# A change to a kernel

A Trainium2 kernel in raw Bass. Each change is traced through the code before it is run; then its result is given, and at the end why.

## The inputs

From the reference program:

~~~python
kernel_name = 'mk_hybrid_d1_jaxref_r8_52f1ac'
~~~

The reference program's inputs, by name, type and shape:

~~~text
L0_attn_a_x: float32 [1, 2048, 256]
L0_attn_a_Wq: float32 [256, 256]
L0_attn_a_bq: float32 [256]
L0_attn_a_Wk: float32 [64, 256]
L0_attn_a_bk: float32 [64]
L0_attn_a_Wv: float32 [64, 256]
L0_attn_a_bv: float32 [64]
L0_attn_a_Wo: float32 [256, 256]
L0_attn_a_bo: float32 [256]
L0_attn_b_Wq: float32 [256, 256]
L0_attn_b_Wk: float32 [256, 256]
L0_attn_b_Wv: float32 [256, 256]
L0_attn_b_Wo: float32 [256, 256]
L0_ffn_gate_W_packed: int32 [2048, 128]
L0_ffn_gate_scales: float32 [2048, 8]
L0_ffn_up_W_packed: int32 [2048, 128]
L0_ffn_up_scales: float32 [2048, 8]
L0_ffn_down_W_packed: int32 [256, 1024]
L0_ffn_down_scales: float32 [256, 64]
~~~

## The kernel

This version passes the check below. Parts that the changes do not touch are left out, as marked.

~~~python
from contextlib import ExitStack
import numpy as np
import concourse.bass as bass
from concourse import mybir
F32 = mybir.dt.float32
F32R = mybir.dt.float32r
I32 = mybir.dt.int32
BF16 = mybir.dt.bfloat16
ALU = mybir.AluOpType
ACT = mybir.ActivationFunctionType
AX = mybir.AxisListType
P = 128
S = 2048
D = 256
NB = S // P
KC = D // P
TW = 512
NT = S // TW
BT = TW // P
HD = 16
NHEAD = 16
GH = 4
NG = NHEAD // GH
QROWS = 3 * HD
HALF = 64
MAXROW = HALF - 1
MASKED = -1.0e30
F = 2048
NF = F // P
# ... lines 30 to 32 left out
VC = 32
WCH = 6 * P
class Tools:
    phases = 0
    whole = None
    def __init__(self, nc, ctx):
        self.nc, self.ctx = nc, ctx
        Tools.phases += 1
        self.at = Tools.phases
    def sb(self, name, shape, dt=F32):
        return self.ctx.enter_context(self.nc.sbuf_tensor(f"{name}_{self.at}", shape, dt))
    def ps(self, name, shape, dt=F32):
        return self.ctx.enter_context(self.nc.psum_tensor(f"{name}_{self.at}", shape, dt))
    def sem(self, name):
        return Tools.whole.enter_context(self.nc.semaphore(f"{name}_{self.at}"))
ONE = 1
# ... lines 49 to 57 stand in the diff
    pe.matmul(out, lh, rl, start=False, stop=False)
    return pe.matmul(out, lh, rh, start=False, stop=stop)
class Carve:
    def __init__(self, plain, rounded):
        self.regions, self.at = {False: plain, True: rounded}, {False: 0, True: 0}
    def take(self, shape, dt=F32):
        n, kind = 1, dt == F32R
        for d in shape:
            n *= d
        part = self.regions[kind][:, self.at[kind]:self.at[kind] + n]
        self.at[kind] += n
        if dt == I32:
            part = part.bitcast(dt)
        names = "abcd"[:len(shape)]
        sizes = {k: d for k, d in zip(names, shape)}
        return part if len(shape) == 1 else part.rearrange(f"p ({' '.join(names)}) -> p {' '.join(names)}", **sizes)
class Dequant:
    def __init__(self, t, carve, io, per):
        self.io, self.per = io, per
        NI = 3 * P
        self.pk = [carve.take((NI,), I32) for _ in range(2)]
        self.mg, self.sg = (carve.take((NI, 2), I32) for _ in range(2))
        self.r1, self.r2, self.mf, self.sf = (carve.take((NI * 2,)) for _ in range(4))
# ... lines 81 to 87 stand in the diff
        if j >= 2:
            sp.wait_ge(self.s_x, j - 1)
        for m, w in enumerate(("gate", "up")):
            sp.dma_start(self.pk[b][:, m * P:(m + 1) * P],
                         io[w].rearrange("(n p) k -> n p k", p=P)[bass.ds(n, 1), :, :].rearrange("o p k -> p (o k)")).then_inc(self.s_ld[b], 16)
        sp.dma_start(self.pk[b][:, 2 * P:3 * P].rearrange("p (h k) -> p h k", h=2),
                     io["down"].rearrange("(h p) k -> p h k", p=P)[:, :, bass.ds(n * 64, 64)]).then_inc(self.s_ld[b], 16)
    def unpack(self, dve, j):
# ... lines 96 to 101 left out
        op.then_inc(self.s_x, 1)
    def transpose(self, pe, j, part, out):
        pe.wait_ge(self.s_wv, j + 1)
        for c in range(3):
            at = (3 * part + c) * P
            last = pe.transpose(out[:, c * P:(c + 1) * P], self.wv[:, at:at + P], self.per["ident"][:, :])
        return last
# ... lines 109 to 115 stand in the diff
        for j in range(NF):
            n, b = j, j % 2
            done = [0]
            def step(op):
                op.then_inc(self.s_c, 1)
                done[0] += 1
                pool.wait_ge(self.s_c, n * CH + done[0])
# ... lines 123 to 139 left out
            pool.wait_ge(s_f, count(j))
            if j >= 2:
                pool.wait_ge(self.s_st[b], 16 * (j // 2))
            pool.tensor_copy(self.st[b][:, 0, :], self.wt[:, :]).then_inc(self.s_c, 1)
            pool.wait_ge(self.s_c, (n + 1) * CH)
            pool.tensor_tensor(self.st[b][:, 1, :], self.wt[:, :], self.st[b][:, 0, :].bitcast(F32),
                               ALU.subtract).then_inc(self.s_hl, 1)
# ... lines 147 to 158 stand in the diff
        self.sm = t.sb("ln_small", [P, 3, NB])
        self.s_c, self.s_xn, self.s_t, self.s_h, self.s_l = (t.sem(n) for n in ("ln_c", "ln_xn", "ln_t", "ln_h", "ln_l"))
    def stats(self, dve, tile):
        x, st, mv = self.per["x"], self.st, self.mv
        blocks = range(tile * BT, (tile + 1) * BT)
        done = tile * 14
        def chained(op, k):
            op.then_inc(self.s_c, 1)
            dve.wait_ge(self.s_c, done + k)
        for b in blocks:
            op = dve.bn_stats(st[:, b, :], x[:, b, :])
        chained(op, 1)
        for b in blocks:
            op = dve.bn_aggr(mv[:, b, :], st[:, b, :])
        chained(op, 2)
    def scales(self, dve, tile):
        mv, done = self.mv, tile * 14
        def chained(op, k):
            op.then_inc(self.s_c, 1)
            dve.wait_ge(self.s_c, done + k)
        c = slice(tile * BT, (tile + 1) * BT)
        ve, y, r = (self.sm[:, k, c] for k in range(3))
        chained(dve.tensor_scalar(ve, mv[:, c, 1], EPS, None, ALU.add), 3)
        chained(dve.tensor_scalar(r.bitcast(I32), ve.bitcast(I32), 1, None, ALU.logical_shift_right), 4)
        chained(dve.tensor_scalar(y.bitcast(I32), r.bitcast(I32), -1.0, float(0x5F375A00), ALU.mult, ALU.add), 5)
        for k in range(3):
            chained(dve.tensor_tensor(r, ve, y, ALU.mult), 6 + 3 * k)
            chained(dve.scalar_tensor_tensor(out=r, in0=r, scalar=-0.5, in1=y, op0=ALU.mult, op1=ALU.mult), 7 + 3 * k)
            chained(dve.scalar_tensor_tensor(out=y, in0=r, scalar=1.5, in1=y, op0=ALU.add, op1=ALU.mult), 8 + 3 * k)
    def norm(self, dve, tile):
        for b in range(BT):
            blk = tile * BT + b
            if tile:
                dve.wait_ge(self.s_t, blk - BT + 1)
            dve.tensor_scalar(self.xn[:, b, :], self.per["x"][:, blk, :], self.mv[:, blk, 0:1],
                              self.sm[:, 1, blk:blk + 1], ALU.subtract, ALU.mult).then_inc(self.s_xn, 1)
    def turn(self, pe, blk):
        pe.wait_ge(self.s_xn, blk + 1)
        n = len(self.slots)
        if blk >= n:
            pe.wait_ge(self.s_l, blk - n + 1)
        for k in range(KC):
# ... lines 201 to 207 stand in the diff
    def low(self, dve, blk):
# ... lines 209 to 216 stand in the diff
LEAD = 24
# ... lines 218 to 223 stand in the diff
    return [[("RL", t, f, 0)] for f in range(3)] if shared else [[("RL", t, f, a) for a in range(2)] for f in range(2)]
def attention_plan(extra):
    order = [(g, t) for g in range(NG) for t in (range(NT) if g % 2 == 0 else range(NT - 1, -1, -1))]
    pairs = [("M", g, t, qb, p, c) for g, t in order for qb in range(BT) for p in range(2) for c in range(t + 1)]
    first, ends, total = [], [], 0
# ... lines 229 to 232 left out
    def ahead(s):
# ... lines 234 to 236 left out
        for k in range(1, len(order) - 1):
            if first[k] <= s < first[k + 1] and (k < NT - 1 or k >= tail):
                start, end = ends[k] + (SLACK if k > 1 else 0), ends[k + 1] + SLACK
# ... lines 240 to 245 stand in the diff
    def pass_rows():
        for r in list(rows):
            r[1] -= 1
# ... lines 249 to 260 left out
    def opening(t, counts, beside=(), after_turn=()):
# ... lines 262 to 284 left out
    turned = {30: ("WL", 1), 36: ("W", 1), 42: ("WL", 2), 50: ("W", 2), 56: ("WL", 3), 64: ("W", 3)} if extra else {}
    late, due, s, step = [], [], 0, 0
    for g, t in order:
        for kb in range(BT * (t + 1)):
# ... lines 289 to 296 left out
            done = late.pop(0) if len(late) == LATE else None
            for h in range(GH):
                if done and h % 2 == 0:
                    at = done[2] - BT * done[1]
                    if at < 2 or h == (0 if at == BT - 1 else 2):
                        plan.append(("PV",) + done + (1 if at >= 2 else h // 2,))
# ... lines 303 to 315 stand in the diff
                    plan.append(x + (1 - h % 2,))
                    made += 1
                    if made % 2 == 0:
# ... lines 319 to 327 left out
            late.append((g, t, kb))
            step += 1
    for done in late:
# ... lines 331 to 337 stand in the diff
        self.shared = layer == "a"
        self.NKP = 1 if self.shared else 2
        self.VW = VC if self.shared else GH * VC
# ... lines 341 to 362 left out
class TileNorm:
    def __init__(self, t, per):
        self.per = per
# ... lines 366 to 368 left out
        self.s_c, self.s_xn = t.sem("ln_c"), t.sem("ln_xn")
# ... lines 370 to 374 left out
    def stats(self, dve, tile):
        x, st, mv = self.per["x"], self.st, self.mv
        blocks = range(tile * BT, (tile + 1) * BT)
        for b in blocks:
            op = dve.bn_stats(st[:, b, :], x[:, b, :])
        self.chained(dve, op)
        for b in blocks:
            op = dve.bn_aggr(mv[:, b, :], st[:, b, :])
        self.chained(dve, op)
    def scales(self, dve, tile, end):
        c = slice(tile * BT, end * BT)
        ve, y, r = (self.sm[:, k, c] for k in range(3))
        self.chained(dve, dve.tensor_scalar(ve, self.mv[:, c, 1], EPS, None, ALU.add))
        self.chained(dve, dve.tensor_scalar(r.bitcast(I32), ve.bitcast(I32), 1, None, ALU.logical_shift_right))
        self.chained(dve, dve.tensor_scalar(y.bitcast(I32), r.bitcast(I32), -1.0, float(0x5F375A00), ALU.mult, ALU.add))
        for k in range(3):
            self.chained(dve, dve.tensor_tensor(r, ve, y, ALU.mult))
            self.chained(dve, dve.scalar_tensor_tensor(out=r, in0=r, scalar=-0.5, in1=y, op0=ALU.mult, op1=ALU.mult))
            self.chained(dve, dve.scalar_tensor_tensor(out=y, in0=r, scalar=1.5, in1=y, op0=ALU.add, op1=ALU.mult))
    def norm(self, dve, out, blk):
        dve.tensor_scalar(out, self.per["x"][:, blk, :], self.mv[:, blk, 0:1],
                          self.sm[:, 1, blk:blk + 1], ALU.subtract, ALU.mult).then_inc(self.s_xn, 1)
def attention_block(nc, io, per, layer):
    rope = layer == "a"
    extra = rope
    with ExitStack() as ctx:
        t_ = Tools(nc, ctx)
        NPR = 4
# ... lines 403 to 411 stand in the diff
        shared, NKP = heads.shared, heads.NKP
        dq = Dequant(t_, late, io, per) if extra else None
        praw = t_.sb("probs", [P, NPR * GH * TW])
# ... lines 415 to 423 stand in the diff
        sel = early.take((4, P), F32R)
        vst = [early.take((BT, NV, VC)) for _ in range(2)]
# ... lines 426 to 436 left out
        ln = TileNorm(t_, per)
        ring = [t_.ps(f"ring{i}", [P, 2, TW]) for i in range(2)]
        ps_s = [t_.ps(f"ps_s{i}", [P, TW]) for i in range(NSB)]
        ps_o = t_.ps("ps_o", [P, TW])
# ... lines 441 to 447 stand in the diff
        s_row = [t_.sem(f"s_max_row{u}") for u in range(2)]
        s_h, s_hi, s_vz, s_v0 = (t_.sem(n) for n in ("s_high", "s_part_hi", "s_v_zero", "s_v_first"))
        s_out = [t_.sem(f"s_part_out{i}") for i in range(NST)]
        s_vd = [t_.sem(f"s_v_out{i}") for i in range(2)]
        if rope:
            s_m, s_id, s_wrot, s_add, s_lo = (t_.sem(n) for n in ("s_memset", "s_ident", "s_w_rot", "s_rope_sum", "s_part_lo"))
            s_wl = [t_.sem(f"s_w_in{i}") for i in range(2)]
            s_x = [t_.sem(f"s_x_in{i}") for i in range(NT)]
            s_bias, s_rope, s_later = t_.sem("s_bias_in"), t_.sem("s_rope_in"), t_.sem("s_scales_in")
            s_bs, s_ra = t_.sem("s_bias_sign"), t_.sem("s_rope_a")
        NF_T, N_OUT = 3 if rope else 2, 16 * 2
        order, plan = attention_plan(extra)
        rank = {x: k for k, x in enumerate(order)}
        def places(steps):
            return {y: n for n, y in enumerate(steps)}
        def second(y):
            return y[0] == "M" and (y[:6] in seen or seen.add(y[:6]))
# ... lines 465 to 474 stand in the diff
        half = [slice(HALF * h, HALF * (h + 1)) for h in range(2)]
        plain = [slice(HALF * h, HALF * h + MAXROW) for h in range(2)]
        shifted = half
        ident, above, below = per["half_ident"], per["above"], per["below"]
        w_groups = [(0, 3, 0), (3, 2, 3), (5, 4, 0), (9, 4, 4)]
        w_landed = [16 * 4, 16 * 2, 16 * 6, 16 * 10]
        def weights(g, part):
            first, n, at = w_groups[g]
            w = per["wt_a"] if first < 5 else per["wt_b"]
            return w[:, part, :, at * P:(at + n) * P].rearrange("p k (c n) -> p c k n", c=n)
        def weights_turned(g, slot):
            n = w_groups[g][1]
# ... lines 487 to 494 stand in the diff
            return slot[:, :, :].rearrange("p a n -> p (a n)")[:, b * VN:(b + 1) * VN]
        block = ctx.enter_context(nc.Block())
# ... lines 497 to 519 left out
        def _(sp):
# ... lines 521 to 542 left out
            def scratch(t, f):
# ... lines 544 to 548 left out
                for a, part in enumerate((hi, lo)):
                    if rope:
                        skip, count = (HD, 64) if f == 2 else (2 * HD, P)
# ... lines 552 to 557 left out
            for y in plan:
                if y[0] == "PJ":
                    scratch(y[1], y[2])
                elif y[0] == "VJ":
                    t = y[1]
                    sp.wait_ge(s_rd, ringed[y] + 1)
                    sp.dma_start(v_scr[t * BT:(t + 1) * BT, :, heads.VW:].rearrange("b p n -> p b n"),
# ... lines 565 to 572 stand in the diff
                elif y[0] == "LD":
                    _, g, k = y
                    if k == 0 and g == 1:
                        sp.wait_ge(heads.s_clr, heads.n_clear)
                        for t in range(NT):
                            written(sp, t)
                    elif k == 0:
# ... lines 580 to 585 stand in the diff
                    sp.wait_ge(s_e, scored[y] + 1)
# ... lines 587 to 594 stand in the diff
                n = ringed[y[:6]]
                if n >= 2:
                    pe.wait_ge(s_rd, n - 1)
                return ring[n % 2]
            def bank(y):
                n = scored[y]
                if n >= NSB:
# ... lines 602 to 608 stand in the diff
                for _ in range(n):
                    pe.matmul(out[:, 0:2 * P], ident[:, 0, :], ident[:, :, :].rearrange("p a n -> p (a n)"),
                              start=True, stop=True)
            beside = 0
            for y in plan:
                if y[0] == "F":
                    warm(y[1])
                elif y[0] == "FM":
                    beside = y[1]
# ... lines 618 to 720 left out
                elif y[0] == "PV":
                    _, g, t, kb, part = y
# ... lines 723 to 727 left out
                    for h in range(GH):
                        v = vg[g][:, kb, 0:VC] if shared else vg[g][:, kb, h * VC:(h + 1) * VC]
                        last = pe.matmul(ps_o[32 * h:32 * h + VC, c], v, pr[n % NPR][:, h, c],
# ... lines 731 to 736 stand in the diff
                    out = slot(y)
                    for b in range(BT):
                        last = pe.transpose(out[:, 0, b * P:(b + 1) * P], ot[:, b * P:(b + 1) * P], per["ident"][:, :])
                    last.then_inc(s_rf, 1)
        @block.scalar
        def _(act):
# ... lines 743 to 755 left out
                op.then_inc(s_wrot, 1)
            for y in plan:
# ... lines 758 to 763 stand in the diff
                    if rope and y[1] == 0:
                        rotated()
                elif y[0] == "PJ":
# ... lines 767 to 770 left out
                    if rope:
                        count = feats(y[2])[1]
# ... lines 773 to 812 left out
        def _(pool):
# ... lines 814 to 854 left out
                pool.tensor_tensor(pad[:, :], per["ident"][:, MAXROW:MAXROW + 1], per["ident"][:, P - 1:P], ALU.add).then_inc(s_pad, 1)
# ... lines 856 to 878 left out
            pool.wait_ge(s_rd, last_v)
            written(pool, NT - 2)
            written(pool, NT - 1)
            pool.wait_ge(s_e, laid_out(NT - 1))
            pool.wait_ge(s_v0, NT)
            heads.clear(pool, 1)
# ... lines 885 to 891 stand in the diff
                _, g, t, qb, p, c = y
                w = TW if c < t else (qb + 1) * P
                dve.tensor_reduce(mp[rank[y[1:3]] % 2][:, qb, 2 * p:2 * p + 2, c], ring[n % 2][:, :, 0:w], AX.X, ALU.max).then_inc(s_rd, 1)
# ... lines 895 to 929 left out
            for y in plan:
# ... lines 931 to 942 left out
                elif y[0] == "W":
                    dve.wait_ge(s_h, turned[y] + 1)
                    dve.tensor_tensor(weights(y[1], 1), weights_turned(y[1], ring[n % 2]), weights(y[1], 0).bitcast(F32),
                                      ALU.subtract).then_inc(s_rd, 1)
                elif y[0] == "TU":
# ... lines 948 to 953 stand in the diff
                    b = part_no(y) % NST
                    dve.wait_ge(s_hi, part_no(y) + 1)
                    dve.tensor_tensor(lo[b], ring[n % 2][:, :, :].rearrange("p a n -> p (a n)"), hi[b].bitcast(F32),
                                      ALU.subtract).then_inc(s_rd, 1)
# ... lines 958 to 974 left out
                elif y[0] == "M" and y in ends:
                    dve.wait_ge(s_rf, n + 1)
                    chunk_max(y[:6], n)
                    if y[3:6] == (BT - 1, 1, y[2]):
                        dve.wait_ge(s_rd, n + 1)
                        tile_max(y[1], y[2])
# ... lines 981 to 1041 stand in the diff
        t = Tools(nc, ctx)
        w = t.sb("w_mlp", [P, NF, 2, WCH], F32R)
        ps_g = [t.ps(f"ps_g{i}", [P, TW]) for i in range(2)]
        ps_u = [t.ps(f"ps_u{i}", [P, TW]) for i in range(2)]
        ps_d = t.ps("ps_d", [P, BT, D])
        ln = NormT(nc, t, per, [t.ps(f"ln_ps{i}", [P, KC, P]) for i in range(2)])
# ... lines 1048 to 1053 left out
        s_w = per["s_w"]
        s_gu, s_sq, s_arg, s_th, s_gl, s_i, s_ih, s_il, s_d, s_dx, s_out = (t.sem(n) for n in (
            "s_gu", "s_sq", "s_arg", "s_tanh", "s_gelu", "s_inter", "s_ih", "s_il", "s_down", "s_dx", "s_out"))
# ... lines 1057 to 1078 stand in the diff
                    pe.wait_ge(s_dx, ONE + i)
# ... lines 1080 to 1102 stand in the diff
                        down(i, n - LAG)
# ... lines 1104 to 1121 stand in the diff
                        act.wait_ge(s_th, ONE + i * NF + (n - 1))
                    act.activation(ta[n % 2][:, :], ps_g[n % 2][:, :], ACT.Square, scale=B ** 0.5).then_inc(s_sq, 1)
                for n in range(NF):
                    first(n)
                    act.wait_ge(s_arg, ONE + i * NF + (n + 1))
                    if not beside or n >= 2:
                        act.wait_ge(s_gl, ONE + i * NF + (n - 1))
                    act.activation(tb[n % 2][:, :], ta[n % 2][:, :], ACT.Tanh, scale=C).then_inc(s_th, 1)
                    if n:
                        third(i, n - 1)
# ... lines 1132 to 1165 stand in the diff
                    if not beside and n == LAG - 1:
                        add(i - 1)
                    dve.wait_ge(s_th, ONE + i * NF + (n + 1))
                    dve.scalar_tensor_tensor(out=tb[b][:, :], in0=tb[b][:, :], scalar=1.0, in1=ps_g[b][:, :],
                                             op0=ALU.add, op1=ALU.mult).then_inc(s_gl, 1)
                    dve.wait_ge(s_gl, ONE + i * NF + (n + 1))
                    if not beside or n >= 2:
                        dve.wait_ge(s_il, ONE + i * NF + (n - 1))
# ... lines 1174 to 1182 stand in the diff
        def _(pool):
            start_from_one(pool, [s_il])
            with pool.Fori(0, NT) as i:
                for n in range(NF):
                    pool.wait_ge(s_ih, ONE + i * NF + (n + 1))
                    pool.tensor_tensor(il[n % NI][:, :], ti[n % 2][:, :], ih[n % NI][:, :].bitcast(F32),
                                       ALU.subtract).then_inc(s_il, 1)
def attend(nc, io, per, layer):
# ... lines 1191 to 1197 stand in the diff
        Tools.whole = ctx
        t = Tools(nc, ctx)
# ... lines 1200 to 1205 stand in the diff
            "below": t.sb("mask_below", [P, 2, P], BF16),
            "q_scr": nc.dram_tensor("q_scr", (2, NHEAD * HD, S), F32, kind="Internal").ap(),
            "k_scr": nc.dram_tensor("k_scr", (2, NHEAD * HD, S), F32, kind="Internal").ap(),
# ... lines 1209 to 1215 stand in the diff
            per.update(wt_a=e.sb("w_t_a", [P, 2, KC, 5 * P], F32R), bo=e.sb("bo", [P, D]),
                       scales=e.sb("scales", [P, NF, 24]), consts=e.sb("consts", [P, 2]))
            attend(nc, io, per, "a")
# ... lines 1219 to 1233 left out
def kernel(**inputs):
# ... lines 1235 to 1237 left out
    arrays, io = {}, {}
    for key, a in [(k, inputs[n]) for k, n in _NAMES.items()] + list(shape_constants().items()):
        a = np.ascontiguousarray(a)
        arrays[f"in_{key}"] = a
        io[key] = nc.dram_tensor(f"in_{key}", a.shape, mybir.dt.from_np(a.dtype), kind="ExternalInput").ap()
# ... lines 1243 to 1246 left out
~~~

## The check

Each version is built for the chip and then run in the instruction-level simulator with its race detector on. The run must end, and the outputs must be finite and agree with the reference within bounds. A version can fail by a data race, a semaphore race, a deadlock, NaN or inf, wrong values, a read of memory that it has not written, or a refusal by the build. The simulator fills memory that was never written with NaN and refuses most reads of bytes that still belong to an earlier tile.

## Change 1, to the kernel above

~~~diff
--- before.py
+++ after.py
@@ -49,9 +49,6 @@
 def start_from_one(eng, sems):
     for sem in sems:
         eng.sem_inc(sem, ONE)
-def hold(eng, per, sem, value):
-    eng.wait_ge(sem, ONE + value)
-    eng.sem_inc(per["held"], 1)
 def split3(pe, out, lhs, rhs, start, stop):
     (lh, ll), (rh, rl) = lhs, rhs
     pe.matmul(out, ll, rh, start=start, stop=False)
@@ -81,7 +78,7 @@
         self.wv, self.wt = (carve.take((2 * NI,)) for _ in range(2))
         self.st = [carve.take((2, WCH), F32R) for _ in range(2)]
         self.s_ld = [t.sem(f"s_dq_ld{i}") for i in range(2)]
-        self.s_st = [t.sem(f"s_dq_st{i}") for i in range(2)]
+        self.s_st = per["s_st"] = [t.sem(f"s_dq_st{i}") for i in range(2)]
         self.s_x, self.s_c, self.s_wv, self.s_hl = (t.sem(n) for n in ("s_dq_x", "s_dq_c", "s_dq_wv", "s_dq_hl"))
     def load(self, sp, j):
         n, b, io = j, j % 2, self.io
@@ -109,7 +106,7 @@
     def fetch(self, act, j, part, src):
         act.wait_ge(self.s_hl, j)
         return act.activation(self.wt[:, part * WCH // 2:(part + 1) * WCH // 2], src[:, 0:WCH // 2], ACT.Copy)
-    def values(self, pool, s_f, count):
+    def values(self, pool, s_f, count, between):
         flat = lambda x: x[:, :, :].rearrange("p n k -> p (n k)")
         r1, r2, mf, sf = self.r1[:, :], self.r2[:, :], self.mf[:, :], self.sf[:, :]
         CH = 8
@@ -147,12 +144,11 @@
             pool.wait_ge(self.s_hl, n + 1)
             pool.dma_start(self.per["w_scr"][bass.ds(n, 1), :, :].rearrange("o p n -> p (o n)"),
                            self.st[b][:, :, :].bitcast(F32).rearrange("p a n -> p (a n)")).then_inc(self.s_st[b], 16)
-        for b in range(2):
-            pool.wait_ge(self.s_st[b], 16 * NF // 2)
+            between(j)
 class NormT:
     def __init__(self, nc, t, per, slots):
         self.nc, self.per, self.slots = nc, per, slots
-        self.xnt = t.sb("xnt", [P, 2, KC, S], F32R)
+        self.xnt = per["xnt"]
         self.xn = t.sb("xn", [P, BT, D])
         self.st = t.sb("ln_stats", [P, NB, 6])
         self.mv = t.sb("ln_meanvar", [P, NB, 2])
@@ -201,7 +197,7 @@
             op = pe.transpose(self.slots[blk % n][:, k, :], self.xn[:, blk % BT, k * P:(k + 1) * P], self.per["ident"][:, :])
         op.then_inc(self.s_t, 1)
     def part(self, hl, blk):
-        return self.xnt[:, hl, :, blk * P:(blk + 1) * P]
+        return self.xnt[:, hl, :, TW + blk * P:TW + (blk + 1) * P]
     def high(self, act, blk):
         act.wait_ge(self.s_t, blk + 1)
         act.activation(self.part(0, blk), self.slots[blk % len(self.slots)][:, :, :], ACT.Copy).then_inc(self.s_h, 1)
@@ -209,8 +205,8 @@
         dve.wait_ge(self.s_h, blk + 1)
         dve.tensor_tensor(self.part(1, blk), self.slots[blk % len(self.slots)][:, :, :], self.part(0, blk).bitcast(F32),
                           ALU.subtract).then_inc(self.s_l, 1)
-    def wait_tile(self, eng, tile):
-        eng.wait_ge(self.s_l, (tile + 1) * BT)
+    def wait_all(self, eng):
+        eng.wait_ge(self.s_l, NB - BT)
     def parts(self, k, cols):
         return self.xnt[:, 0, k, cols], self.xnt[:, 1, k, cols]
 SLACK = 14
@@ -218,6 +214,8 @@
 LOADS = 13
 WARM = {(0, 0): 8, (0, 1): 24}
 LATE = 2
+PRE = 2
+BO_AT = 4
 def projection(t, shared):
     return [("PJ", t, f) for f in range(3 if shared else 2)] + [("VJ", t)]
 def relayout(t, shared):
@@ -240,6 +238,9 @@
                 return min(total, start + (end - start) * (s - first[k]) // (first[k + 1] - first[k]))
         return min(total, max(e + SLACK - max(f - s, 0) for e, f in zip(ends, first)))
     plan, made, rows, turns = [], 0, [], []
+    def projected(t):
+        out = [("AT", t, 0), ("AT", t, 1), ("OP", t, 0), ("OP", t, 1)]
+        return out + [("MS", t), ("MN", t), ("MT", t)] if t == NT - 1 else out
     def after(x):
         if x[3:6] == (BT - 1, 1, x[2]):
             rows.append([("R", x[1], x[2]), 2 if x[1:3] == (0, 0) else 4])
@@ -303,13 +304,17 @@
                     if h:
                         pass_turns()
                     if h == 0 and at == BT - 1:
-                        turns.append([("O",) + done[:2], 3])
+                        turns.append([("O",) + done[:2], 3 if done[0] < NG - 1 else 1])
+                        if done[0] == NG - 1:
+                            turns += [[y, 2 + k] for k, y in enumerate(projected(done[1]))]
                 while rows and rows[0][0][1:] == (g, t):
                     pass_rows()
                 due += later.get(s, [])
                 if made % 2 == 0:
                     plan += due + [o for o, n in turns if n < 0]
                     due, turns = [], [o for o in turns if o[1] >= 0]
+                if (g, t, kb, h) == (NG - 1, NT - 2, 0, 0):
+                    plan += [("WP", n) for n in range(PRE)]
                 plan.append(("S", g, t, kb, h))
                 if made < ahead(s) or made % 2:
                     x = pairs[made // 2]
@@ -331,7 +336,9 @@
         for half in range(2):
             if half or done[2] - BT * done[1] < 2:
                 plan.append(("PV",) + done + (half,))
-    return order, plan + [o for o, _ in turns] + [("O",) + order[-1]]
+        plan += [o for o, _ in turns[:2]]
+        turns = turns[2:]
+    return order, plan + [o for o, _ in turns] + [("O",) + order[-1]] + projected(order[-1][1])
 class Heads:
     def __init__(self, t_, carves, per, layer):
         self.per, self.layer = per, layer
@@ -403,9 +410,10 @@
         NSB = 3
         NV = NG if rope else NHEAD
         VN = NV * HD
-        u_plain, r_plain = NB * (VC if rope else GH * VC), 8272 if rope else 5120
-        u_round, r_round = 2 * S + (S if rope else 2 * S), 9216 if rope else 8704
-        unit = [t_.sb("unit_plain", [P, u_plain]), t_.sb("unit_rounded", [P, u_round], F32R)]
+        u_plain, r_plain = NB * (VC if rope else GH * VC), 7424 if rope else 4096
+        r_round = 9216 if rope else 8704
+        xnt_ = per["xnt"]
+        unit = [t_.sb("unit_plain", [P, u_plain]), xnt_[:, :, :, :].rearrange("p a k s -> p (a k s)")]
         region = [t_.sb("region_plain", [P, r_plain]), t_.sb("region_rounded", [P, r_round], F32R)]
         early, late = Carve(*region), Carve(*region)
         heads = Heads(t_, [Carve(*unit), late], per, layer)
@@ -415,9 +423,9 @@
         probs = Carve(praw, None)
         pr = [probs.take((GH, TW)) for _ in range(NPR)]
         nat = Carve(praw, None).take((3, D))
-        nat_late = t_.sb("nat_late", [P, 4, D]) if rope else None
-        xnt = [early.take((2, KC, TW), F32R) for _ in range(2)]
-        xn = early.take((BT, D))
+        nat_late = t_.sb("nat_late", [P, 4, D])
+        xt = [early.take((2, KC, TW), F32R) for _ in range(2)]
+        xn = nat_late
         NST = 3 if rope else 2
         width_st = TW if rope else 2 * TW
         hi, lo = ([early.take((width_st,), F32R) for _ in range(NST)] for _ in range(2))
@@ -441,7 +449,7 @@
         qt, kt, vg = ([x[g % 2] for g in range(NG)] for x in (heads.qt, heads.kt, heads.vg))
         q_scr, k_scr, v_scr = per["q_scr"], per["k_scr"], per["v_scr_" + layer]
         x, wt = per["x"], per["wt_" + layer]
-        s_ld = t_.sem("s_group_in")
+        s_ld, s_bo = t_.sem("s_group_in"), t_.sem("s_bo_added")
         s_sel, s_pad = t_.sem("s_select"), t_.sem("s_key_pad")
         s_rf, s_rd, s_neg, s_s, s_e, s_pv, s_ot, s_rc = (t_.sem(n) for n in (
             "s_ring_full", "s_ring_done", "s_neg", "s_scores", "s_exp", "s_pv", "s_ot", "s_recip"))
@@ -465,10 +473,13 @@
         scored_kinds = ("S", "R", "T", "RL")
         seen = set()
         ends = places([y for y in plan if second(y)])
-        ringed = places(list(dict.fromkeys(y[:6] for y in plan if y[0] in ("M", "O", "W", "TU", "PJ", "VJ"))))
+        ringed = places(list(dict.fromkeys(y[:6] for y in plan if y[0] in ("M", "O", "W", "TU", "PJ", "VJ", "AT", "OP", "MT"))))
         scored, rows = places([y for y in plan if y[0] in scored_kinds]), places([y for y in plan if y[0] == "R"])
         pvs = places([y[:4] for y in plan if y[0] == "PV" and y[4] == 1])
-        turned = places([y for y in plan if y[0] in ("W", "TU")])
+        turned = places([y for y in plan if y[0] in ("W", "TU", "AT", "MT")])
+        att_halves = [y for y in plan if y[0] == "AT"]
+        out_of = {("OP",) + y[1:]: k for k, y in enumerate(att_halves)}
+        wo = 3 * P if rope else 6 * P
         last_v = ringed[("VJ", NT - 1)] + 1
         def part_no(y):
             return y[1] * NF_T + y[2]
@@ -487,8 +498,17 @@
             return slot[:, :, :].rearrange("p a n -> p (a n)")[:, 0:n * D].rearrange("p (c k n) -> p c k n", c=n, k=KC)
         def tile_turned(slot):
             return slot[:, :, :].rearrange("p a n -> p (a n)").rearrange("p (b k n) -> p b k n", b=BT, k=KC)
+        def half_turned(slot):
+            return slot[:, 0, :].rearrange("p (b k n) -> p b k n", b=BT // 2, k=KC)
+        def att_part(k, part):
+            at = TW + k % 2 * 2 * P
+            return xnt_[:, part, :, at:at + 2 * P]
+        def first_part(part):
+            return xnt_[:, part, :, 0:TW].rearrange("p k (b n) -> p b k n", b=BT)
+        def half_blocks(y):
+            return slice(y[1] * BT + y[2] * (BT // 2), y[1] * BT + (y[2] + 1) * (BT // 2))
         def tile_part(t, part):
-            return xnt[t % 2][:, part, :, :].rearrange("p k (b n) -> p b k n", b=BT)
+            return xt[t % 2][:, part, :, :].rearrange("p k (b n) -> p b k n", b=BT)
         def feats(f):
             return (f * P, 64 if f == 2 else P)
         def v_block(slot, b):
@@ -565,8 +585,7 @@
                                  vst[t % 2][:, :, heads.VW // VC:, :].rearrange("p b h d -> p b (h d)")).then_inc(s_vd[t % 2], 16)
                 elif y[0] == "WL":
                     g = y[1]
-                    if g > 1:
-                        sp.wait_ge(s_rf, ringed[("W", g - 1)] + 1)
+                    sp.wait_ge(s_rf, ringed[("W", g - 1) if g > 1 else ("TU", NT - 1)] + 1)
                     at, n, _ = w_groups[g]
                     for c in range(n):
                         sp.dma_start(nat_late[:, c, :], whole[at + c]).then_inc(s_wl[1], 16)
@@ -580,6 +599,14 @@
                         gone = order[(g - 1) * NT - 1]
                         sp.wait_ge(s_pv, pvs[("PV",) + gone + (BT * (gone[1] + 1) - 1,)] + 1)
                     heads.load(sp, g, k, s_ld)
+                elif y[0] == "WP":
+                    n = y[1]
+                    if n == 0:
+                        gone = order[(NG - 1) * NT - 1]
+                        sp.wait_ge(s_pv, pvs[("PV",) + gone + (BT * (gone[1] + 1) - 1,)] + 1)
+                    sp.wait_ge(per["s_st"][n], 16)
+                    sp.dma_start(xnt_[:, n, :, 2 * TW:2 * TW + WCH].bitcast(F32),
+                                 per["w_scr"][n, :, :].rearrange("p (a n) -> p a n", a=2)).then_inc(per["s_pre"][n], 16)
                 elif y[0] == "R":
                     _, g, t = y
                     k = rows[y]
@@ -587,8 +614,6 @@
                     for p in range(2):
                         sp.dma_start(qt[g][MAXROW:MAXROW + HALF + 1:HALF, p, t * TW:(t + 1) * TW].bitcast(F32),
                                      row[k % 2][2 * p:2 * p + 2, :].bitcast(F32)).then_inc(s_row[k % 2], 16)
-            if rope:
-                sp.wait_ge(s_later, 16 * 5)
         @block.tensor
         def _(pe):
             def slot(y):
@@ -602,7 +627,7 @@
                     pe.wait_ge(s_e, n - NSB + 1)
                 return ps_s[n % NSB]
             def parts(t, k, cols=slice(0, TW)):
-                return xnt[t % 2][:, 0, k, cols], xnt[t % 2][:, 1, k, cols]
+                return xt[t % 2][:, 0, k, cols], xt[t % 2][:, 1, k, cols]
             def columns(w, k, at, n):
                 return w[:, 0, k, at:at + n], w[:, 1, k, at:at + n]
             def warm(n, out=ps_o):
@@ -731,6 +756,32 @@
                                          start=kb == 0 and part == 0, stop=kb == BT * (t + 1) - 1)
                     if part:
                         last.then_inc(s_pv, 1)
+                elif y[0] == "AT":
+                    t, a = y[1:]
+                    if a == 0:
+                        pe.wait_ge(s_rd, ringed[("O", NG - 1, t)] + 1)
+                    out = half_turned(slot(y))
+                    for b, blk in enumerate(range(t * BT + a * (BT // 2), t * BT + (a + 1) * (BT // 2))):
+                        for k in range(KC):
+                            op = pe.transpose(out[:, b, k, :], per["att"][:, blk, k * P:(k + 1) * P], per["ident"][:, :])
+                    op.then_inc(s_rf, 1)
+                elif y[0] == "OP":
+                    n = out_of[y]
+                    pe.wait_ge(s_rd, ringed[("AT",) + y[1:]] + 1)
+                    out = slot(y)
+                    for b in range(BT // 2):
+                        c = slice(b * P, (b + 1) * P)
+                        for k in range(KC):
+                            op = split3(pe, out[:, 0, b * D:(b + 1) * D], (att_part(n, 0)[:, k, c], att_part(n, 1)[:, k, c]),
+                                        columns(wt, k, wo, D), k == 0, k == KC - 1)
+                    op.then_inc(s_rf, 1)
+                elif y[0] == "MT":
+                    out = tile_turned(slot(y))
+                    for b in range(BT):
+                        pe.wait_ge(ln.s_xn, NB + b + 1)
+                        for k in range(KC):
+                            op = pe.transpose(out[:, b, k, :], nat_late[:, b, k * P:(k + 1) * P], per["ident"][:, :])
+                    op.then_inc(s_rf, 1)
                 elif y[0] == "O":
                     _, g, t = y
                     pe.wait_ge(s_ot, rank[g, t] + 1)
@@ -758,6 +809,16 @@
                 if y[0] == "W":
                     act.wait_ge(s_rf, ringed[y] + 1)
                     act.activation(weights(y[1], 0), weights_turned(y[1], ring[ringed[y] % 2]), ACT.Copy).then_inc(s_h, 1)
+                elif y[0] == "AT":
+                    n = out_of[("OP",) + y[1:]]
+                    act.wait_ge(s_rf, ringed[y] + 1)
+                    if n >= 2:
+                        act.wait_ge(s_rf, ringed[("OP",) + att_halves[n - 2][1:]] + 1)
+                    act.activation(att_part(n, 0).rearrange("p k (b n) -> p b k n", b=BT // 2), half_turned(ring[ringed[y] % 2]),
+                                   ACT.Copy).then_inc(s_h, 1)
+                elif y[0] == "MT":
+                    act.wait_ge(s_rf, ringed[y] + 1)
+                    act.activation(first_part(0), tile_turned(ring[ringed[y] % 2]), ACT.Copy).then_inc(s_h, 1)
                 elif y[0] == "TU":
                     act.wait_ge(s_rf, ringed[y] + 1)
                     act.activation(tile_part(y[1], 0), tile_turned(ring[ringed[y] % 2]), ACT.Copy).then_inc(s_h, 1)
@@ -885,7 +946,14 @@
             if extra:
                 for j in range(2):
                     dq.load(pool, j)
-                dq.values(pool, s_e, lambda j: scored[("T", j, 1)] + 1)
+                def add_bias(j):
+                    t = j - BO_AT
+                    if 0 <= t < NT:
+                        xs = x[:, t * BT:(t + 1) * BT, :]
+                        pool.tensor_tensor(xs, xs, per["bo"][:, :].unsqueeze(1).to_broadcast([P, BT, D]), ALU.add).then_inc(s_bo, 1)
+                pool.wait_ge(s_later, 16 * 5)
+                pool.wait_ge(ln.s_xn, NB)
+                dq.values(pool, s_e, lambda j: scored[("T", j, 1)] + 1, add_bias)
         @block.vector
         def _(dve):
             def chunk_max(y, n):
@@ -948,6 +1016,30 @@
                     dve.wait_ge(s_h, turned[y] + 1)
                     dve.tensor_tensor(tile_part(y[1], 1), tile_turned(ring[n % 2]), tile_part(y[1], 0).bitcast(F32),
                                       ALU.subtract).then_inc(s_rd, 1)
+                elif y[0] == "AT":
+                    m = out_of[("OP",) + y[1:]]
+                    dve.wait_ge(s_h, turned[y] + 1)
+                    dve.tensor_tensor(att_part(m, 1).rearrange("p k (b n) -> p b k n", b=BT // 2), half_turned(ring[n % 2]),
+                                      att_part(m, 0).bitcast(F32).rearrange("p k (b n) -> p b k n", b=BT // 2),
+                                      ALU.subtract).then_inc(s_rd, 1)
+                elif y[0] == "OP":
+                    dve.wait_ge(s_rf, n + 1)
+                    if rope:
+                        dve.wait_ge(s_bo, NT)
+                    xs = x[:, half_blocks(y), :]
+                    dve.tensor_tensor(xs, xs, ring[n % 2][:, 0, :].rearrange("p (b d) -> p b d", d=D), ALU.add).then_inc(s_rd, 1)
+                elif y[0] == "MS":
+                    dve.wait_ge(s_rd, ringed[("OP", y[1], 1)] + 1)
+                    ln.stats(dve, y[1])
+                    ln.scales(dve, y[1], y[1] + 1)
+                elif y[0] == "MN":
+                    dve.wait_ge(s_rf, ringed[("W", 3) if rope else ("TU", NT - 1)] + 1)
+                    for b in range(BT):
+                        ln.norm(dve, nat_late[:, b, :], y[1] * BT + b)
+                elif y[0] == "MT":
+                    dve.wait_ge(s_h, turned[y] + 1)
+                    dve.tensor_tensor(first_part(1), tile_turned(ring[n % 2]), first_part(0).bitcast(F32),
+                                      ALU.subtract).then_inc(s_rd, 1)
                 elif y[0] == "PJ" and rope:
                     rope_parts(y)
                 elif y[0] == "PJ":
@@ -981,61 +1073,6 @@
                 elif y[0] == "O":
                     dve.wait_ge(s_rf, n + 1)
                     normalize(y[1], y[2], n)
-def output_phase(nc, io, per, layer):
-    wo = 3 * P if layer == "a" else 6 * P
-    with ExitStack() as ctx:
-        t = Tools(nc, ctx)
-        ps = [t.ps(f"at_ps{i}", [P, KC, P]) for i in range(2)]
-        po = [t.ps(f"o_ps{i}", [P, D]) for i in range(2)]
-        at = [t.sb(f"att_t{i}", [P, 2, KC, P], F32R) for i in range(2)]
-        s_t, s_h, s_l, s_o, s_x, s_b = (t.sem(n) for n in ("s_t", "s_h", "s_l", "s_o", "s_x", "s_b"))
-        att, x, wt = per["att"], per["x"], per["wt_" + layer]
-        block = ctx.enter_context(nc.Block())
-        @block.tensor
-        def _(pe):
-            def turn(b):
-                if b >= 2:
-                    pe.wait_ge(s_l, b - 1)
-                for k in range(KC):
-                    last = pe.transpose(ps[b % 2][:, k, :], att[:, b, k * P:(k + 1) * P], per["ident"][:, :])
-                last.then_inc(s_t, 1)
-            turn(0)
-            for b in range(NB):
-                if b + 1 < NB:
-                    turn(b + 1)
-                pe.wait_ge(s_l, b + 1)
-                if b >= 2:
-                    pe.wait_ge(s_x, b - 1)
-                for k in range(KC):
-                    a = at[b % 2]
-                    last = split3(pe, po[b % 2][:, :], (a[:, 0, k, :], a[:, 1, k, :]),
-                                  (wt[:, 0, k, wo:wo + D], wt[:, 1, k, wo:wo + D]), k == 0, k == KC - 1)
-                last.then_inc(s_o, 1)
-        @block.scalar
-        def _(act):
-            for b in range(NB):
-                act.wait_ge(s_t, b + 1)
-                if b >= 2:
-                    act.wait_ge(s_o, b - 1)
-                act.activation(at[b % 2][:, 0, :, :], ps[b % 2][:, :, :], ACT.Copy).then_inc(s_h, 1)
-        def add(dve, b):
-            dve.wait_ge(s_o, b + 1)
-            if layer == "a":
-                dve.wait_ge(s_b, b + 1)
-            dve.tensor_tensor(x[:, b, :], x[:, b, :], po[b % 2][:, :], ALU.add).then_inc(s_x, 1)
-        @block.vector
-        def _(dve):
-            for b in range(NB):
-                dve.wait_ge(s_h, b + 1)
-                dve.tensor_tensor(at[b % 2][:, 1, :, :], ps[b % 2][:, :, :], at[b % 2][:, 0, :, :].bitcast(F32),
-                                  ALU.subtract).then_inc(s_l, 1)
-                if b:
-                    add(dve, b - 1)
-            add(dve, NB - 1)
-        @block.gpsimd
-        def _(pool):
-            for b in range(NB if layer == "a" else 0):
-                pool.tensor_tensor(x[:, b, :], x[:, b, :], per["bo"][:, :], ALU.add).then_inc(s_b, 1)
 def mlp_phase(nc, io, per, store):
     LAG = 2
     with ExitStack() as ctx:
@@ -1057,22 +1094,26 @@
         block = ctx.enter_context(nc.Block())
         C = 0.7978845608028654
         B = 0.044715
+        tiles = [NT - 1] + list(range(NT - 1))
         @block.sync
         def _(sp):
-            for n in range(NF):
+            for b in range(2):
+                sp.wait_ge(per["s_st"][b], 16 * NF // 2)
+            for n in list(range(PRE, NF)) + list(range(PRE)):
                 sp.dma_start(w[:, n, :, :].bitcast(F32).rearrange("p a n -> p (a n)"), per["w_scr"][n, :, :]).then_inc(s_w[n], 16)
             if store:
                 ov = io["out"].rearrange("o (b p) d -> p (o b) d", p=P)
-                with sp.Fori(0, NT) as i:
-                    hold(sp, per, s_dx, i + 1)
-                    sp.dma_start(ov[:, bass.ds(i * BT, BT), :], per["x"][:, bass.ds(i * BT, BT), :]).then_inc(s_out, 16)
+                for i, at in enumerate(tiles):
+                    sp.wait_ge(s_dx, ONE + i + 1)
+                    sp.dma_start(ov[:, at * BT:(at + 1) * BT, :], per["x"][:, at * BT:(at + 1) * BT, :]).then_inc(s_out, 16)
                 sp.wait_ge(s_out, 16 * NT)
         @block.tensor
         def _(pe):
             start_from_one(pe, [s_gu, s_d])
-            for b in range(BT):
-                ln.turn(pe, b)
-            ln.wait_tile(pe, 0)
+            def weight(i, n, part, at):
+                if isinstance(i, int) and i == 0 and n < PRE:
+                    return ln.xnt[:, n, part, 2 * TW + at.start:2 * TW + at.stop]
+                return w[:, n, part, at]
             def down(i, n):
                 pe.wait_ge(s_il, ONE + i * NF + (n + 1))
                 if n == 0:
@@ -1080,23 +1121,25 @@
                 for b in range(BT):
                     c = slice(b * P, (b + 1) * P)
                     last = split3(pe, ps_d[:, b, :], (ih[n % NI][:, c], il[n % NI][:, c]),
-                                  (w[:, n, 0, 4 * P:6 * P], w[:, n, 1, 4 * P:6 * P]), n == 0 and b % 2 == 0,
+                                  (weight(i, n, 0, slice(4 * P, 6 * P)), weight(i, n, 1, slice(4 * P, 6 * P))), n == 0 and b % 2 == 0,
                                   n == NF - 1 and b % 2 == 1)
                 last.then_inc(s_d, 1)
             def tile(i):
-                beside = isinstance(i, int)
-                cols = slice(0, TW) if beside else bass.ds(i * TW, TW)
+                beside = isinstance(i, int) and i == 0
+                cols = slice(i * TW, (i + 1) * TW) if isinstance(i, int) else bass.ds(i * TW, TW)
                 for n in range(NF):
                     if beside and 3 <= n < 3 + NB - BT:
-                        ln.turn(pe, BT + n - 3)
-                    if beside:
+                        ln.turn(pe, n - 3)
+                    if beside and n < PRE:
+                        pe.wait_ge(per["s_pre"][n], 32 if store else 16)
+                    elif beside:
                         pe.wait_ge(s_w[n], 32 if store else 16)
                     if not beside or n >= 2:
                         pe.wait_ge(s_i, ONE + i * NF + (n - 1))
                     for m, out in enumerate((ps_g[n % 2], ps_u[n % 2])):
                         for k in range(KC):
                             o = (2 * m + k) * P
-                            last = split3(pe, out[:, :], (w[:, n, 0, o:o + P], w[:, n, 1, o:o + P]),
+                            last = split3(pe, out[:, :], (weight(i, n, 0, slice(o, o + P)), weight(i, n, 1, slice(o, o + P))),
                                           ln.parts(k, cols), k == 0, k == KC - 1)
                     last.then_inc(s_gu, 1)
                     if n >= LAG:
@@ -1104,18 +1147,19 @@
                     elif not beside:
                         down(i - 1, NF + n - LAG)
             tile(0)
-            ln.wait_tile(pe, NT - 1)
-            with pe.Fori(1, NT) as i:
+            ln.wait_all(pe)
+            for n in range(PRE):
+                pe.wait_ge(s_w[n], 32 if store else 16)
+            tile(1)
+            with pe.Fori(2, NT) as i:
                 tile(i)
             for n in range(NF - LAG, NF):
                 down(NT - 1, n)
         @block.scalar
         def _(act):
             start_from_one(act, [s_sq, s_th, s_ih])
-            for b in range(BT):
-                ln.high(act, b)
             def tile(i):
-                beside = isinstance(i, int)
+                beside = isinstance(i, int) and i == 0
                 def first(n):
                     act.wait_ge(s_gu, ONE + i * NF + (n + 1))
                     if not beside or n >= 2:
@@ -1132,34 +1176,31 @@
                     elif not beside:
                         third(i - 1, NF - 1)
                     if beside and 3 <= n < 3 + NB - BT:
-                        ln.high(act, BT + n - 3)
+                        ln.high(act, n - 3)
             def third(i, n):
                 act.wait_ge(s_i, ONE + i * NF + (n + 1))
                 if not isinstance(i, int) or i or n >= NI:
                     act.wait_ge(s_d, ONE + i * NF + (n - NI + 1))
                 act.activation(ih[n % NI][:, :], ti[n % 2][:, :], ACT.Copy).then_inc(s_ih, 1)
             tile(0)
-            with act.Fori(1, NT) as i:
+            tile(1)
+            with act.Fori(2, NT) as i:
                 tile(i)
             third(NT - 1, NF - 1)
         @block.vector
         def _(dve):
             start_from_one(dve, [s_arg, s_gl, s_i, s_dx])
-            ln.stats(dve, 0)
-            ln.scales(dve, 0)
-            ln.norm(dve, 0)
-            for b in range(BT):
-                ln.low(dve, b)
             def add(i):
                 dve.wait_ge(s_d, ONE + i * NF + NF)
-                x = per["x"][:, bass.ds(i * BT, BT), :]
+                first = tiles[i] * BT if isinstance(i, int) else (i - 1) * BT
+                x = per["x"][:, bass.ds(first, BT), :]
                 dve.tensor_tensor(x, x, ps_d[:, :, :], ALU.add).then_inc(s_dx, 1)
             def tile(i):
-                beside = isinstance(i, int)
+                beside = isinstance(i, int) and i == 0
                 for n in range(NF):
                     b = n % 2
                     if beside and n % BT < 3 and n // BT + 1 < NT:
-                        (ln.stats, ln.scales, ln.norm)[n % BT](dve, n // BT + 1)
+                        (ln.stats, ln.scales, ln.norm)[n % BT](dve, n // BT)
                     dve.wait_ge(s_sq, ONE + i * NF + (n + 1))
                     dve.scalar_tensor_tensor(out=ta[b][:, :], in0=ta[b][:, :], scalar=1.0, in1=ps_g[b][:, :],
                                              op0=ALU.add, op1=ALU.mult).then_inc(s_arg, 1)
@@ -1174,9 +1215,10 @@
                     dve.scalar_tensor_tensor(out=ti[b][:, :], in0=ps_u[b][:, :], scalar=0.5, in1=tb[b][:, :],
                                              op0=ALU.mult, op1=ALU.mult).then_inc(s_i, 1)
                     if beside and 3 <= n < 3 + NB - BT:
-                        ln.low(dve, BT + n - 3)
+                        ln.low(dve, n - 3)
             tile(0)
-            with dve.Fori(1, NT) as i:
+            tile(1)
+            with dve.Fori(2, NT) as i:
                 tile(i)
             add(NT - 1)
         @block.gpsimd
@@ -1191,7 +1233,6 @@
     with ExitStack() as ctx:
         per["att"] = Tools(nc, ctx).sb("attended", [P, NB, D])
         attention_block(nc, io, per, layer)
-        output_phase(nc, io, per, layer)
 def build(nc, io):
     Tools.phases = 0
     with ExitStack() as ctx:
@@ -1200,6 +1241,7 @@
         per = {
             "x": t.sb("x", [P, NB, D]),
             "wt_b": t.sb("w_t_b", [P, 2, KC, 8 * P], F32R),
+            "xnt": t.sb("xnt", [P, 2, KC, S], F32R),
             "ident": t.sb("ident", [P, P]),
             "half_ident": t.sb("half_ident", [P, 2, P], BF16),
             "above": t.sb("mask_above", [P, 2, P], BF16),
@@ -1209,7 +1251,7 @@
             "v_scr_a": nc.dram_tensor("v_scr_a", (NB, P, NG * VC), F32, kind="Internal").ap(),
             "v_scr_b": nc.dram_tensor("v_scr_b", (NB, P, NHEAD * VC), F32, kind="Internal").ap(),
             "w_scr": nc.dram_tensor("w_scr", (NF, P, 2 * WCH), F32, kind="Internal").ap(),
-            "held": t.sem("s_held"), "s_w": [t.sem(f"s_w{n}") for n in range(NF)],
+            "s_pre": [t.sem(f"s_w_first{n}") for n in range(PRE)], "s_w": [t.sem(f"s_w{n}") for n in range(NF)],
         }
         with ExitStack() as first:
             e = Tools(nc, first)
~~~

### Trace

1. Hunks in order.
   - `hold` goes. `s_st` is published in `per`, and the closing waits of `values` are replaced by `between(j)`.
   - `xnt` becomes persistent, and `NormT.part` shifts by TW.
   - The plan gains AT, OP, MS, MN, MT and WP; the O countdown changes for the last group.
   - `unit` rounded becomes a flat view of `xnt`; `r_plain` shrinks; `xn` becomes `nat_late`.
   - `ringed` and `turned` grow. New helpers `att_part`, `first_part` and `half_turned` appear.
   - WL waits on TU(3). WP loads weights into `xnt`.
   - PE, ACT, DVE and Pool branches are added.
   - `output_phase` goes.
   - The MLP handles tile 3 first, with tile(0) and tile(1) unrolled and `Fori(2, NT)` after.

2. Do the carved regions still fit?
   - `xnt` holds 2*2*2048 = 8192 words. Layer b needs 4S = 8192, layer a needs 6144.
   - Layer a late plain: 512 (V) + 768 (pk) + 1536 (mg, sg) + 3072 (r1, r2, mf, sf) + 1536 (wv, wt) = 7424, exactly `r_plain`. Early plain was at most 8272; minus 1024 for `xn` that gives 7248.
   - Layer b early plain: vst is 2*4*16*32 = 4096, exact.
   - Rounded regions are unchanged: b early is 512 + 4096 + 4096 = 8704.
   - Layer a's footprint grows by 8 KiB minus 3.3 KiB; layer b's is level. Some allocations are left out, so a total cannot be formed.

3. Who owns the bytes of `xnt` late in attention?
   - Group 3 is odd, so it uses the late carve; group 2 uses `unit`.
   - In each (part, k) row of 2048 columns, `first_part` takes 0-511, `att_part` 512-767 or 768-1023, and WP 1024-1791. These are disjoint.
   - WP waits for the last PV of group 2, which PE issues after that group's scores; matmuls finish in program order, as the Trainium skill's TensorE page states.
   - AT writes follow `s_rf` of a transpose issued in group 3. No overlap remains.

4. Can WP read `w_scr` early? Block 0 is the first store on `s_st[0]` and block 1 the first on `s_st[1]`. The next store on each waits for 16 first, so 16 identifies one DMA in full. In layer b the value stands at 128. `s_pre[n]` reaches 16 in layer a and 32 in layer b, matching `32 if store else 16`.

5. Ring counters.
   - AT, OP and MT each give one `s_rf` on PE and one `s_rd` on DVE. AT and MT each give one `s_h` on ACT. All engines follow plan order, so `ringed` and `turned` agree.
   - For half n = 2, ACT waits for the OP of half 0 before overwriting `att_part(0)`. DVE's low write comes after that `s_h`.
   - OP puts two 256-column groups into bank 0 of the slot. The second start clears bits after the first group has finished, so nothing accumulates wrongly.
   - PE's OP waits `s_rd` of AT, so both parts exist. That wait also covers W 1, which wrote the output weights earlier on DVE.

6. Plan tail. For (3,1), the turns enter when its last PV is taken, in the second step of (3,0). Three calls of `pass_turns` remain against a largest countdown of 5, so only O and the first AT flush there and the rest are left over. The late loop takes at most two leftovers per PV, then O(3,0) and `projected(0)` follow. For t = 3, O has countdown 1 and AT starts at 2, so list order keeps O first. The even `made` test keeps them out of an M pair.

7. Does `nat_late` carry two tenants at once? WL 1 waits for the transpose of TU(3), the last read of `xn`; MN waits for W 3 in layer a and TU(3) in layer b; PE's MT waits `s_xn` 17 to 20. The bytes are ordered. Could sp stall for TU(3) before issuing something TU(3) needs? The key of `turned` is in a left-out line. If it is the kb step, step 30 is past step 24, where tile 3 of group 0 starts, and TU(3) is behind. The printed lines show no cycle.

8. Bias. Pool waits `s_xn` 16, so all first norms have read x, then adds tiles 0-3 at j = 4..7. DVE's OP waits `s_bo` 4. The first OP is near step 136 of 160, while T 7 is about the middle of sixteen transposes; the exact place is left out. Pool touches only SBUF here.

9. The removed `s_st` waits: can MLP writes overtake a store still reading `st`?
   - From the start of `att`, layer a has att 16 KiB, unit_plain 2, region_plain 29, region_rounded 36; `st` is the last 12 KiB, ending at 83 KiB.
   - If `wt_a`, `bo`, `scales` and `consts` are freed first, `w` starts about 12.5 KiB lower and ends near 83.5 KiB; otherwise it ends at 96.
   - Either way `st` lies under `w`, and `w` is written only by sp after both `s_st` reach 128. The same wait covers the DRAM read.

10. MLP order.
    - Tile 0 reads columns 0-511, which hold x tile 3 from MT. Tile i reads i*TW, where `part` puts x tile i-1.
    - `add(0)` takes tiles[0] = 3, `add(1)` inside the loop takes (1-1)*BT = 0, `add(3)` takes 2. The store list is 3, 0, 1, 2 and agrees.
    - `down(0, 14)` and `down(0, 15)` inside tile(1) use `w`; `down(1, 0)` has i = 1 and uses `w`, with `s_w[0]` and `s_w[1]` waited.

11. Does the shifted norm overwrite the prefetched weights? Block 4 lands at column 1024. Its `high` waits `s_t` 5, from PE's turn(4) at n = 7; the last prefetched read is `down(0, 1)` at n = 3. That is ordered by PE completion.

12. Could the norm deadlock? Norm(1) at DVE n = 6 needs `s_t` up to 4, turn(3) at PE n = 6, which needs `s_xn` 4, `s_l` 2 and `s_i` from DVE n = 4. Norm(2) at n = 10 needs `s_t` 8: turn(7) at PE n = 10 with `s_l` 6, from `low(5)` at n = 8. The last, block 11, falls at n = 14, and `wait_all` takes 12. Each wait points backward.

13. Weighing: no fault is established. The riskiest new access is the reuse of `st`'s bytes by `w` with Pool's final waits gone; sp's `wait_ge(per["s_st"][b], 16 * NF // 2)` closes it. Residual risk lies in layer a's space and the unseen placement of T and WL. The forecast is a pass.

Verdict before the run: it passes the check (chance of passing: 79 in 100).

### Result

The version passed the check. It also gave the right result on a Trainium2 chip.

## Why change 1 passed

A near version failed with a semaphore race:

~~~text
SemaphoreRace: PE (I-9554) waits for semaphore $100 s_w_first_1 >= 16, which can be met by SP (I-225) (incremented it to 16) and also by SP (I-227) (incremented it to 32): on hardware the wait may pass after either.
~~~

From that version to this one:

~~~diff
--- before.py
+++ after.py
@@ -607,5 +607,5 @@
                     sp.wait_ge(per["s_st"][n], 16)
                     sp.dma_start(xnt_[:, n, :, 2 * TW:2 * TW + WCH].bitcast(F32),
-                                 per["w_scr"][n, :, :].rearrange("p (a n) -> p a n", a=2)).then_inc(per["s_pre"], 16)
+                                 per["w_scr"][n, :, :].rearrange("p (a n) -> p a n", a=2)).then_inc(per["s_pre"][n], 16)
                 elif y[0] == "R":
                     _, g, t = y
@@ -1132,5 +1132,5 @@
                         ln.turn(pe, n - 3)
                     if beside and n < PRE:
-                        pe.wait_ge(per["s_pre"], 16 * (PRE * store + n + 1))
+                        pe.wait_ge(per["s_pre"][n], 32 if store else 16)
                     elif beside:
                         pe.wait_ge(s_w[n], 32 if store else 16)
@@ -1252,5 +1252,5 @@
             "v_scr_b": nc.dram_tensor("v_scr_b", (NB, P, NHEAD * VC), F32, kind="Internal").ap(),
             "w_scr": nc.dram_tensor("w_scr", (NF, P, 2 * WCH), F32, kind="Internal").ap(),
-            "s_pre": t.sem("s_w_first"), "s_w": [t.sem(f"s_w{n}") for n in range(NF)],
+            "s_pre": [t.sem(f"s_w_first{n}") for n in range(PRE)], "s_w": [t.sem(f"s_w{n}") for n in range(NF)],
         }
         with ExitStack() as first:
~~~

The easiest place to break is the prefetch of the first two MLP weight blocks. `WP` issues two DMAs into `xnt_`, and PE reads block n once `pe.wait_ge(per["s_pre"][n], 32 if store else 16)` passes.

The line that keeps it right is `"s_pre": [t.sem(f"s_w_first{n}") for n in range(PRE)]`. Each block has its own semaphore, so in layer a 16 can only mean that block's DMA. Its second increment comes in layer b, where PE waits for 32.

The near version had one `s_pre`, and PE waited for `16 * (PRE * store + n + 1)`. With `store` false that is 16 for n = 0 and 32 for n = 1. SP does not wait for the first DMA before it issues the second. The message names the first case: the wait for 16 on `s_w_first_1` can be met by I-225 (to 16) and by I-227 (to 32).

The deciding rule comes from the message and from the Trainium skill's page on DMA. Up to 16 engines each post a +1, so two DMAs in flight on one semaphore can reach 16 while the first is still incomplete. PE could then multiply by weights that have not landed. The near version's behaviour on a chip was not run.

The trace in hindsight. One detail in step 12 is false. PE calls `ln.turn(pe, n - 3)` before that iteration's wait on `s_i`, so turn(3) at PE n = 6 needs `s_i` only from DVE n = 3, by the wait at PE n = 5, and not from DVE n = 4. The conclusion stands, since that wait on `s_i` is for an earlier increment and `s_l` 2 comes from `low(1)` at DVE n = 4, still before n = 6. Step 4 decides the case: it counts `s_pre[n]` at 16 in layer a and 32 in layer b against `32 if store else 16`. It does not say why one semaphore per block is needed, and step 13 ranks the reuse of `st` as riskiest instead.

Step 2 forms no total because allocations are left out; the accepted build settles the space. Step 7 guesses the key of `turned`, and step 8 guesses where T 7 falls; the completed run settles that neither placement deadlocks. Step 9 places `st` and `w` without the left-out allocations, and SP's waits for 128 on both `s_st` semaphores guard only the writes to `w`. The run under the race detector reported no other MLP write racing with a store that still reads `st`.

To carry over. When a change prefetches several blocks with DMAs that can be in flight together, and a reader waits per block, check that each block's DMA increments its own semaphore. Then check the waited value for each later reuse, here 16 in layer a and 32 in layer b.
